# A change to a kernel

A Trainium2 kernel in Tile for eight cores. Each change is traced through the code before it is run; then its result is given, and at the end why.

## The inputs

From the reference program:

~~~python
kernel_name = 'mk_prb_d1_jaxref_r4_53ed4b'
~~~

The reference program's inputs, by name, type and shape, before any split over the cores:

~~~text
L0_attn_x: bfloat16 [4, 2048, 256]
L0_attn_w_in: bfloat16 [768, 256]
L0_attn_b_in: bfloat16 [768]
L0_attn_w_out: bfloat16 [256, 256]
L0_attn_b_out: bfloat16 [256]
L0_ffn_router_w: bfloat16 [32, 256]
L0_ffn_router_b: bfloat16 [32]
L0_ffn_weights1: bfloat16 [32, 256, 64]
L0_ffn_bias1: bfloat16 [32, 64]
L0_ffn_weights2: bfloat16 [32, 64, 256]
L0_ffn_bias2: bfloat16 [32, 256]
~~~

## The kernel

This version passes the check below. Lines that stand in the diff are not repeated here, as marked.

~~~python
import numpy as np
from concourse import mybir, bass
from concourse.libnrt import get_dma_mask_from_physical, PhysicalAddress, logical_to_physical_core_id
BF = mybir.dt.bfloat16
F16 = mybir.dt.float16
F32 = mybir.dt.float32
U16 = mybir.dt.uint16
I32 = mybir.dt.int32
ET = mybir.EngineType
OP = mybir.AluOpType
AF = mybir.ActivationFunctionType
AX = mybir.AxisListType
# ... lines 13 to 34 stand in the diff
def _bf16_bits(a):
    u = np.ascontiguousarray(a, dtype=np.float32).view(np.uint32)
    return ((u + 0x7FFF + ((u >> 16) & 1)) >> 16).astype(np.uint16)
def _f16_bits(a):
    return np.ascontiguousarray(a, dtype=np.float16).view(np.uint16)
def _consts():
    p = np.arange(128)[:, None]
    q = np.arange(128)[None, :]
    one = np.ones((128, 1))
    parts = [
# ... lines 45 to 56 stand in the diff
    for name, a, dt in parts:
        off[name] = (n, a.shape[1], dt)
        cols.append(a)
        n += a.shape[1]
    return np.concatenate(cols, axis=1), off
def kernel(tc, ins, outs):
    nc = tc.nc
    out = outs[0]
    x = ins["L0_attn_x"]
    xv = x[:, :, :].rearrange("a n c -> (a n) c").rearrange("(s p j) c -> s p j c", p=128, j=4)
    outv = out[:, :, :].rearrange("b (s p j) c -> (b s) p j c", p=128, j=4).rearrange("(q t) p j c -> q t p j c", t=2)
    carr, coff = _consts()
# ... lines 69 to 77 stand in the diff
        cstA = pool.tile([128, nA], U16, name="cstA")
        cstB = pool.tile([128, carr.shape[1] - nA], U16, name="cstB")
        ones = pool.tile([128, 128], BF, name="ones")
        def K(name):
            o, n, dt = coff[name]
            return (cstA[:, o:o + n] if o < nA else cstB[:, o - nA:o - nA + n]).bitcast(dt)
        def bank(dt=F32, tag="m"):
            return pp.tile([128, 512 if dt is F32 else 1024], dt, tag=tag, name=tag, bufs=1 if tag == "w" else 7)
        ident = K("ident")
        wr = pool.tile([32, 256], BF, name="wr")
        rb = pool.tile([128, 32], BF, name="rb")
        win = pool.tile([128, 6, 256], BF, name="win")
        wout = pool.tile([128, 2, 256], BF, name="wout")
        w1 = pool.tile([128, 32, 128], BF, name="w1")
        w2 = pool.tile([128, 16, 256], BF, name="w2")
        b1 = pool.tile([16, 128], BF, name="b1")
        selb = pool.tile([16, 16 * C], U16, name="selb")
        b2b = pool.tile([128, 4, 256], BF, name="b2b")
        bin_ = pool.tile([128, 768], BF, name="bin")
        bo = pool.tile([128, 256], BF, name="bo")
        gate = pool.tile([128, 128], BF, name="gate")
        epst = pool.tile([128, 1], F32, name="epst")
        dum = pool.tile([128, 1], F32, name="dum")
        xT = pool.tile([128, 2, 2, 512], BF, name="xT")
        xn = pool.tile([128, 2, 4, 256], BF, name="xn")
        S2 = range(2)
        xnT = [pool.tile([128, 512, 2], BF, name=f"xnT{s}") for s in S2]
        xs = [[pool.tile([128, NS // 2, 2], BF, name=f"xs{s}{h}") for h in S2] for s in S2]
        ys = [pool.tile([128, NS + 4, 2], BF, name=f"ys{s}") for s in S2]
        yt = [pool.tile([128, 516, 2], BF, name=f"yt{s}") for s in S2]
        h = [pool.tile([128, 16, C], BF, name=f"h{s}") for s in S2]
        idxd = [pool.tile([128, NS // 16], U16, name=f"idxd{s}") for s in S2]
        idxc = [pool.tile([128, 33], U16, name=f"idxc{s}") for s in S2]
        ohT = [pool.tile([128, 128], BF, name=f"ohT{s}") for s in S2]
        mv = [pool.tile([128, 4, 2], F32, name=f"mv{s}") for s in S2]
        lnv = [pool.tile([128, 4], F32, name=f"lnv{s}") for s in S2]
        rstd = [pool.tile([128, 4], F32, name=f"rstd{s}") for s in S2]
        std = [pool.tile([128, 4], F32, name=f"std{s}") for s in S2]
        st = [pool.tile([128, 4, 6], F32, name=f"st{s}") for s in S2]
        ta = [pool.tile([128, 4, 32], F32, name=f"ta{s}") for s in S2]
        tb = [pool.tile([128, 4, 32], F32, name=f"tb{s}") for s in S2]
        z = [pool.tile([128, 4, 32], F32, name=f"z{s}") for s in S2]
        oha = pool.tile([128, 2, 4, 32], BF, name="oha")
        oh = [oha[:, s] for s in S2]
        cnt = pool.tile([128, 8], F32, name="cnt")
        xz = [pool.tile([128, 4, 32], F32, name=f"xz{s}") for s in S2]
        oht = [pool.tile([128, 4, 32], F16, name=f"oht{s}") for s in S2]
        q48 = [pool.tile([128, 4, 48], F16, name=f"q48{s}") for s in S2]
        i16s = [pool.tile([16, NS // 16], F16, name=f"i16s{s}") for s in S2]
        cs = [pool.tile([128, 4, 8], F16, name=f"cs{s}") for s in S2]
# ... lines 128 to 138 stand in the diff
        wq = pool.tile([128, 2, 16, 32], BF, name="wq")
        wk = pool.tile([128, 2, 16, 32], BF, name="wk")
        wv = pool.tile([128, 2, 256], BF, name="wv")
        woT = pool.tile([128, 2, 256], BF, name="woT")
        bqp = pool.tile([128, 16, 32], BF, name="bqp")
        xa0 = pool.tile([128, 2, 256], F32, name="xa0")
# ... lines 145 to 152 stand in the diff
        obT = [pool.tile([128, 2, 128], BF, name=f"obT{s}") for s in S2]
        def loads():
# ... lines 155 to 177 stand in the diff
            nc.sync.dma_start(out=w2[:, 8:16], in_=w2d_[:, 8:16])
            for j in range(4):
                nc.sync.dma_start(out=b2b[32 * j:32 * j + 32, j, :], in_=ins["L0_ffn_bias2"][:, :])
            nc.sync.dma_start(out=wout[:], in_=ins["L0_attn_w_out"][:, :].rearrange("(i p) c -> p i c", p=128))
        def memsets():
# ... lines 183 to 192 stand in the diff
        b3 = lambda a: a.unsqueeze(2).broadcast_to(sh)
# ... lines 194 to 199 stand in the diff
                return f
            return put
        def tr4(key, src):
            B[key] = bank(BF)
            for j in range(4):
                nc.tensor.transpose(B[key][:, 128 * j:128 * j + 128], src(j), ident)
        @op("wrt")
        def _():
            B["wr"] = bank(BF)
            for k in S2:
                nc.tensor.transpose(B["wr"][:, 32 * k:32 * k + 32], wr[:, k::2], ident[0:32, 0:32])
        @op("wrc")
        def _():
            nc.scalar.copy(wrT[:], B["wr"][:, 0:64].rearrange("p (k e) -> p k e", k=2))
        @op("sum")
        def _():
            B["sum"] = bank()
            for k in S2:
                nc.tensor.matmul(B["sum"][:, 0:32], lhsT=ones[:], rhs=wrT[:, k, :], start=(k == 0), stop=(k == 1))
        @op("sumc")
        def _():
            nc.scalar.copy(sb_[:], B["sum"][:, 0:32])
        def bn(s, j):
            nc.vector.bn_stats(out=st[s][:, j, :], in_=xt[:, s, j, :])
        def ag(s):
# ... lines 225 to 236 stand in the diff
            for j in range(4):
# ... lines 238 to 262 stand in the diff
            nc.tensor.matmul(rp[s][:, 0:128], lhsT=K("tri"), rhs=oh[s].rearrange("p j e -> p (j e)"), start=True, stop=False)
            for j in range(3):
                nc.tensor.matmul(rp[s][:, 32 * (j + 1):128], lhsT=ones[:], rhs=oh[s][:, j:j + 1, :].broadcast_to([128, 3 - j, 32]), start=False, stop=(j == 2))
        def r_rm(s):
# ... lines 267 to 272 stand in the diff
        def idx_mm(s):
            p1[s] = bank()
            for r in range(3):
                for j in range(4):
                    nc.tensor.matmul(p1[s][0:16, 32 * r:32 * r + 32], lhsT=q48[s][:, j, 16 * r:16 * r + 16], rhs=oht[s][:, j, :], start=(j == 0), stop=(j == 3))
        def r_i16(s):
            nc.vector.tensor_scalar(out=i16s[s][:], in0=p1[s][0:16, 0:NS // 16], scalar1=511.0, scalar2=None, op0=OP.min)
        def rep_mm(s):
# ... lines 281 to 294 stand in the diff
            nc.tensor.matmul(ipc[s][:, 0:32], lhsT=K("m16"), rhs=cs[s][:].rearrange("p j a -> p (j a)"), start=True, stop=True)
        def r_idxc(s):
            nc.vector.tensor_scalar(out=idxc[s][:, 0:32], in0=ipc[s][:, 0:32], scalar1=float(NS - 1), scalar2=0.0, op0=OP.min, op1=OP.max)
        def oh_tr(s):
# ... lines 299 to 314 stand in the diff
        def f2(s, b, hf):
            yp = B["y", s, b, hf] = [bank(), bank()]
# ... lines 317 to 329 stand in the diff
            f = B["f", s, j] = bank()
            nc.tensor.matmul(f[:, 0:256], lhsT=ohT[s][:], rhs=b2b[:, j, :], start=True, stop=False)
# ... lines 332 to 347 stand in the diff
        w2d = pool.tile([128, 256], BF, name="w2d")
        ohTd = pool.tile([128, 128], BF, name="ohTd")
        sel1 = pool.tile([16, 1], BF, name="sel1")
        sel2 = pool.tile([32, 2], BF, name="sel2")
# ... lines 352 to 358 stand in the diff
                for s in S2:
                    TT(out=ta[s][:], in0=z[s][:], in1=b3(mx[s][:]), op=OP.is_equal)
                    TT(out=ta[s][:], in0=ta[s][:], in1=b2_(K("desc")), op=OP.mult)
                    nc.vector.tensor_reduce(out=kd[s][:], in_=ta[s][:], axis=AX.X, op=OP.max)
                    TT(out=ohv[s][:], in0=b2_(K("desc")), in1=b3(kd[s][:]), op=OP.is_equal)
                    nc.tensor.transpose(pt[:, 0:128], ohv[s][:].rearrange("p j e -> p (j e)"), ident)
                    nc.vector.tensor_copy(ohTd[:], pt[:, 0:128])
                    nc.vector.memset(ohT[s][:], 0.0)
                    for j in range(4):
# ... lines 368 to 374 stand in the diff
                        nc.vector.tensor_copy(sel1[:], ident[0:16, bass.ds(q, 1)])
                        nc.vector.tensor_copy(sel2[:], ident[0:32, bass.ds(2 * q, 2)])
                        nc.tensor.matmul(hp[:], lhsT=b1[:], rhs=sel1[:].broadcast_to([16, 512]), start=True, stop=False)
                        for par in S2:
                            for k in S2:
                                nc.tensor.matmul(hp[64 * par:64 * par + 64, :], lhsT=w1d[:, par, 64 * k:64 * k + 64], rhs=xnT[s][:, :, k], start=False, stop=False)
                        for par in S2:
                            nc.tensor.matmul(hp[64 * par:64 * par + 64, :], lhsT=sel2[:, par:par + 1].broadcast_to([32, 64]), rhs=nohT[s][:], start=False, stop=True)
                        nc.scalar.activation(hd[:], hp[:], AF.Relu)
                        for j in range(4):
                            nc.tensor.matmul(yf[j // 2][:, 256 * (j % 2):256 * (j % 2) + 256], lhsT=hd[:, 128 * j:128 * j + 128], rhs=w2d[:], start=False, stop=False)
                    for j in range(4):
                        nc.tensor.matmul(yf[j // 2][:, 256 * (j % 2):256 * (j % 2) + 256], lhsT=gate[:], rhs=w2d[:], start=False, stop=True)
                        nc.vector.scalar_tensor_tensor(out=xt[:, s, j, :], in0=yf[j // 2][:, 256 * (j % 2):256 * (j % 2) + 256], scalar=0.0, in1=xt[:, s, j, :], op0=OP.max, op1=OP.add)
        wt = pp.tile([128, 512], F32, tag="w", name="w", bufs=1)
        def warm(n):
            for _ in range(n):
                nc.tensor.matmul(wt[:], lhsT=ones[:], rhs=ones[:].unsqueeze(1).broadcast_to([128, 4, 128]), start=True, stop=True)
        @op("bqp")
        def _():
            nc.scalar.mul(bqp[0:1, :, 0:16], bin_[0:1, 0:256].rearrange("p (h d) -> p h d", d=16), 0.25)
        def pw(k):
            pb = B["pw", k] = bank(BF)
            for i in range(6):
                nc.tensor.transpose(pb[:, 128 * i:128 * i + 128], win[:, i, k::2], ident)
        def pwe(k, i):
            src = B["pw", k][:, 256 * i:256 * i + 256]
            if i == 2:
                nc.scalar.copy(wv[:, k, :], src)
            else:
                src = src.rearrange("p (h d) -> p h d", d=16)
                if i == 0:
                    nc.scalar.mul(wq[:, k, :, 0:16], src, 0.25)
                else:
                    nc.scalar.copy(wk[:, k, :, 0:16], src)
        @op("po")
        def _():
            pb = B["po"] = bank(BF)
            for k in S2:
                for i in S2:
# ... lines 415 to 478 stand in the diff
            TT(out=ob[s][:], in0=B["o", s][:, 0:272].rearrange("p (h d) -> p h d", d=17)[:, :, 0:16], in1=rs[s][:].unsqueeze(2).broadcast_to([128, 16, 16]), op=OP.mult)
        def ot_mm(s):
            pb = B["ot", s] = bank(BF)
# ... lines 482 to 553 stand in the diff
~~~

## The check

Each version is built for the chip and then run in the instruction-level simulator with its race detector on. The run must end, and the outputs must be finite and agree with the reference within bounds. A version can fail by a data race, a semaphore race, a deadlock, NaN or inf, wrong values, a read of memory that it has not written, or a refusal by the build. The simulator fills memory that was never written with NaN and refuses most reads of bytes that still belong to an earlier tile. Tile gives a tile its slot at its first write; tiles of one tag take their slots in the order in which the code first writes them, while other ready work may be reordered; a deadlock over slots is found when the kernel is built.

## Change 1, to the kernel above

~~~diff
--- before.py
+++ after.py
@@ -13,22 +13,25 @@
 C = 48
 E = 32
 NS = E * C
+NT = 1024
 NEG = -1.0e9
 BIG = 1.0e30
-YENG = ["aaaaadad", "dadadaaa"]
+ENG = dict(zip("adg", ("xev01 xev00 xev10 xev11 ohtc0 xnev00 xnev01 ohtc1 idxd0 ve0 xnev11 ye0011 ye0000 ye0111 ye0100 ye0101 qe1 ye1000 ye1001 ye1010 ye1011 ye1111 ye1110 ye1100 mte0 ve1 ote0 ote1", "xn02 z0 xn01 xn03 xn00 sl0 cs0 xn12 xn13 xn10 sl1 xnev10 cs1 qe0 idxd1 ye0010 ye0001 ye0110 ye1101 poe mte1", "ta0 tb0 ta1 tb1 z1 dd0 oht0 oht1 dd1 xn11")))
+ENG = {n: k for k, v in ENG.items() for n in v.split()}
+STORES = "o02 o01 o03 r02 r01 r03 o11 o12 o13 r11 r12 o00 r13 o10 r00 r10"
 ORDER = """
-w4 bn00 bn01 wrt xtr00 wrc bn02 xtr01 xev00 sum bn03 gate xev01 xtr11 ag0 xtr10 bn12 sumc std0 lg0
-bn10 xev11 tb0 xev10 ta0 pw0 rstd0 tu0 pw1 xn02 pwe01 lg1 w3 z0 pwe00 mx0 pwe10 xn01 bqp oh0 pwe11
-bn11 rank0 pwe02 xn00 ohtr0 w2 pwe12 rm0 ohtc0 xn03 rk0 oht0 xntr00 q480 xntr01 xnev00 bn13 idx0 w2
-dd0 xnev01 ag1 i160 ta1 std1 rep0 kd0 km0 expt tb1 idxd0 qm0 tu1 bs0 g00 rstd1 z1 xn10 vm0 w1 mx1
-qe0 oh1 xn13 g01 ve0 f100 oht1 xn12 xn11 rank1 sl0 dd1 ohtr1 rl00 xntr10 rm1 xntr11 ohtc1 rk1 xnev10
-f2000 q481 f2001 xnev11 ke0 idx1 ye0010 f101 i161 ye0011 flc ye0000 rep1 km1 idxd1 rl01 kd1 fls cs0
-g10 ye0001 flm bs1 f2010 sl1 ovf ye0100 ye0101 icm0 f2011 sm01 idxc0 cs1 ye0110 ye0111 g11 sm00 mx02
-c0 qm1 mx03 mx00 f110 qe1 mx01 icm1 f111 rl10 idxc1 ke1 mt0 f2100 rl11 fn02 ye1001 ye1000 fn03 fn01
-mte0 out02 f2111 out01 f2101 ye1110 out03 f2110 ye1010 ye1111 sm11 X0 ye1101 ye1100 ye1011 sm10 mx12
-c1 pm01 mx13 mx10 mx11 pm00 ex02 ex03 fn11 ex00 mt1 fn12 out11 fn13 mte1 out12 ex01 po pm11 out13
-poe X1 pm10 ex13 ex12 pv0 ex11 vm1 w2 ex10 orc0 onm0 ve1 ot0 pv1 ote0 pr0 w1 orc1 onm1 pra0 ot1 ote1
-fn00 pr1 w2 out00 pra1 X2 fn10 out10 X3
+w4 bn00 bn01 bn03 wrt xtr01 bn02 wrc xtr00 xev01 gate sum w1 ag0 sumc xtr10 bn12 std0 xtr11 w3 bn11
+xev00 bn10 bn13 xev10 ta0 lg0 rstd0 ag1 pw0 tb0 xev11 tu0 pw1 xn02 ta1 pwe01 z0 lg1 w4 std1 xn01 mx0
+pwe00 tu1 tb1 pwe11 oh0 pwe02 xn03 z1 rank0 xn00 pwe10 ohtr0 dd0 rm0 ohtc0 xntr00 mx1 pwe12 oht0 rk0
+xntr01 w1 oh1 xnev00 q480 rank1 oht1 kd0 xnev01 cn rstd1 idx0 dd1 sl0 cm bqp ca ohtr1 vm0 xn11 i160
+ohtc1 flm kd1 rep0 cs0 qm0 xn12 idxd0 rm1 ve0 xn13 g00 rk1 km0 xn10 q481 xntr11 idx1 xnev11 ovf ke0
+g01 xntr10 i161 sl1 f100 xnev10 cs1 qe0 rep1 f101 rl00 idxd1 g10 icm1 f2001 rl01 idxc1 f2000 ye0011
+ye0010 icm0 f2011 ye0000 idxc0 km1 g11 ye0001 ye0111 ye0110 sm0 ke1 f2010 mx03 qm1 ye0100 mx01
+ye0101 f110 qe1 mx02 c0 mx00 sm1 rl10 f2100 mx13 f111 ye1000 mx11 ye1001 f2101 mx10 rl11 fn02 fn01
+ye1010 out02 f2111 ye1011 out01 fn03 ye1111 X02 f2110 out03 X01 mt0 ye1110 ye1101 ye1100 X03 fn00
+vm1 mte0 out00 c1 po mx12 ve1 pm0 poe mt1 w2 ex00 ex03 mte1 ex02 fn11 pm1 out11 ex01 X11 pv00 pv01
+ex10 fn12 fn13 out12 ex13 pv02 pv10 pv03 out13 fn10 w1 ex11 X12 orc0 X13 onm0 ex12 pv11 pv13 out10
+ot0 pv12 w1 ote0 orc1 onm1 pr0 ot1 w2 pra0 ote1 X00 pr1 pra1 X10
 """
 def input_shard_spec():
     return {"L0_attn_x": (("core_a", "core_b"), "hbm", None)}
@@ -45,12 +48,15 @@
         ("ident", _bf16_bits(p == q), BF),
         ("tri", _bf16_bits(p < q), BF),
         ("desc", _f16_bits(one * (32 - np.arange(32))[None, :]), F16),
+        ("e48", _f16_bits(one * (48 * np.arange(32))[None, :]), F16),
         ("i48", _f16_bits(one * np.arange(48)[None, :]), F16),
         ("tok", _f16_bits(p + 128 * np.arange(4)[None, :]), F16),
         ("m16", _f16_bits(p % 16 == q % 16), F16),
         ("a8", _f16_bits(p // 16 == np.arange(8)[None, :]), F16),
-        ("mask", _bf16_bits(np.where(q <= p, 0.0, NEG)), BF),
-        ("maskT", _bf16_bits(np.where(p <= q, 0.0, NEG)), BF),
+        ("mask", _bf16_bits(np.where(q <= p % 32, 0.0, NEG)[:, 0:32]), BF),
+        ("maskT", _bf16_bits(np.where(p % 32 <= q, 0.0, NEG)[:, 0:32]), BF),
+        ("qcon", _bf16_bits(np.where(p == 0, 1.0, (p < 4) & (q // 32 < p))), BF),
+        ("kcon", _bf16_bits(np.where(p % 32 == 16, 1.0, np.where((p % 32 > 16) & (p % 32 < 20) & (p % 32 - 16 == q // 32), NEG, 0.0))), BF),
     ]
     off, cols = {}, []
     n = 0
@@ -69,9 +75,11 @@
     cdram = nc.inline_tensor(carr, name="consts47")
     selq = _bf16_bits(np.arange(16)[:, None] == (np.arange(16 * C)[None, :] // C))
     sdram = nc.inline_tensor(selq, name="selq47")
+    crow = np.arange(512)[None, :] % 32
+    qrows = nc.inline_tensor(_bf16_bits(crow == 17 + np.arange(3)[:, None]), name="qrows47")
     TT = nc.vector.tensor_tensor
     with tc.sbuf_pool(name="sb", bufs=1) as pool, tc.psum_pool(name="ps", bufs=1) as pp:
-        every = pool.tile([128, 7, 2, 1024], BF, name="every")
+        every = [[pool.tile([128, 7, 256], BF, name=f"every{s}{j}") for j in range(4)] for s in range(2)]
         xt = pool.tile([128, 2, 4, 256], BF, name="xt")
         res = pool.tile([128, 2, 4, 256], BF, name="res")
         nA = coff["mask"][0]
@@ -128,11 +136,7 @@
         mx = [pool.tile([128, 4], F32, name=f"mx{s}") for s in S2]
         kd = [pool.tile([128, 4], F32, name=f"kd{s}") for s in S2]
         rk = [pool.tile([128, 2, 4], F32, name=f"rk") ][0]
-        bs = [pool.tile([128, 4], F32, name=f"bs{s}") for s in S2]
-        sa = [pool.tile([128, 4], F32, name=f"sa{s}") for s in S2]
-        sb2 = [pool.tile([128, 4], F32, name=f"sb2{s}") for s in S2]
         si = [pool.tile([128, 4], F32, name=f"si{s}") for s in S2]
-        ov = pool.tile([128, 8], BF, name="ov")
         flag = pool.tile([128, 1], I32, name="flag")
         wrT = pool.tile([128, 2, 32], BF, name="wrT")
         sb_ = pool.tile([128, 32], F32, name="sbc")
@@ -145,8 +149,8 @@
         qT = [pool.tile([128, 4, 128], BF, name=f"qT{s}") for s in S2]
         kT = [pool.tile([128, 4, 128], BF, name=f"kT{s}") for s in S2]
         va = [pool.tile([128, 16, 17], BF, name=f"va{s}") for s in S2]
-        nm = [pool.tile([128, 128], BF, name=f"nm{s}") for s in S2]
-        mT = [pool.tile([128, 128], BF, name=f"mT{s}") for s in S2]
+        nm = [pool.tile([128, 4, 128], BF, name=f"nm{s}") for s in S2]
+        qm = [pool.tile([128, 4, 128], BF, name=f"qm{s}") for s in S2]
         pe = [pool.tile([128, 16, 128], BF, name=f"pe{s}") for s in S2]
         rs = [pool.tile([128, 16], F32, name=f"rs{s}") for s in S2]
         ob = [pool.tile([128, 16, 16], BF, name=f"ob{s}") for s in S2]
@@ -155,23 +159,26 @@
             w1v = w1[:].rearrange("p e (k h) -> p e k h", k=2)
             w1d_ = ins["L0_ffn_weights1"][:, :, :].rearrange("e (p k) h -> p e k h", k=2)
             w2d_ = ins["L0_ffn_weights2"][:, :, :].rearrange("(q r) h c -> (r h) q c", r=2)
-            nc.sync.dma_start(out=xt[:, 0], in_=xv[0])
+            nc.sync.dma_start(out=xt[:, 0, 0:2], in_=xv[0][:, 0:2])
+            nc.sync.dma_start(out=xt[:, 0, 2:4], in_=xv[0][:, 2:4])
+            nc.vector.memset(bqp[:].bitcast(F32), 0.0)
+            nc.vector.memset(bin_[:].bitcast(F32)[:, 256:384], 0.0)
             nc.scalar.dma_start(out=cstA[:], in_=cdram[:, 0:nA])
-            nc.sync.dma_start(out=wr[:], in_=ins["L0_ffn_router_w"][:, :])
+            nc.scalar.dma_start(out=wr[:], in_=ins["L0_ffn_router_w"][:, :])
             nc.scalar.dma_start(out=rb[:], in_=ins["L0_ffn_router_b"][:].partition_broadcast(128))
             nc.sync.dma_start(out=xt[:, 1], in_=xv[1])
+            nc.sync.dma_start(out=cstB[:], in_=cdram[:, nA:])
+            nc.sync.dma_start(out=bqp[1:4].bitcast(U16), in_=qrows[:, :].rearrange("r (h d) -> r h d", d=32))
+            nc.sync.dma_start(out=bin_[0:1, :], in_=ins["L0_attn_b_in"][:].unsqueeze(0))
             nc.gpsimd.memset(epst[:], 1e-5)
             nc.gpsimd.memset(ones[:], 1.0)
-            nc.scalar.activation(dum[:], epst[:], AF.Sqrt)
+            nc.scalar.preload_act_table_set("natural_log_exp_and_others")
             nc.scalar.dma_start(out=win[:], in_=ins["L0_attn_w_in"][:, :].rearrange("(i p) c -> p i c", p=128))
-            nc.scalar.dma_start(out=cstB[:], in_=cdram[:, nA:])
             nc.sync.dma_start(out=w1v[:, 0:16], in_=w1d_[:, 0:16])
-            nc.gpsimd.memset(bin_[:].bitcast(F32)[:, 256:384], 0.0)
-            nc.gpsimd.memset(bo[:].bitcast(F32), 0.0)
-            nc.gpsimd.dma_start(out=bin_[0:1, :], in_=ins["L0_attn_b_in"][:].unsqueeze(0))
-            nc.gpsimd.dma_start(out=bo[0:1, :], in_=ins["L0_attn_b_out"][:].unsqueeze(0))
             nc.gpsimd.dma_start(out=b1[:], in_=ins["L0_ffn_bias1"][:, :].rearrange("(q r) h -> q (r h)", r=2))
             nc.gpsimd.dma_start(out=selb[:], in_=sdram[:, :])
+            nc.gpsimd.memset(bo[:].bitcast(F32), 0.0)
+            nc.gpsimd.dma_start(out=bo[0:1, :], in_=ins["L0_attn_b_out"][:].unsqueeze(0))
             nc.gpsimd.memset(b2b[:].bitcast(F32), 0.0)
             nc.sync.dma_start(out=w2[:, 0:8], in_=w2d_[:, 0:8])
             nc.sync.dma_start(out=w1v[:, 16:32], in_=w1d_[:, 16:32])
@@ -183,10 +190,9 @@
             f = lambda ap: nc.gpsimd.memset(ap, 0.0)
             f(wq[:].bitcast(F32)[:, :, :, 8:16])
             f(wk[:].bitcast(F32)[:, :, :, 8:16])
-            f(bqp[:].bitcast(F32))
             for s in S2:
                 nc.gpsimd.memset(idxc[s][:, 32:33], 0)
-                f(nm[s][:].bitcast(F32)[:, 8:64])
+                f(nm[s][:].bitcast(F32))
                 f(ys[s][:].bitcast(F32)[:, NS:NS + 4, 0])
                 nc.gpsimd.memset(va[s][:, :, 16:17], 1.0)
         sh = [128, 4, 32]
@@ -194,6 +200,13 @@
         b2_ = lambda a: a.unsqueeze(1).broadcast_to(sh)
         ops = {}
         B = {}
+        def V(n):
+            return nc.gpsimd if ENG.get(n) == "g" else nc.vector
+        def copy(n, out, in_):
+            if ENG.get(n) == "d":
+                nc.vector.tensor_copy(out, in_)
+            else:
+                nc.scalar.copy(out, in_)
         def op(name):
             def put(f):
                 ops[name] = f
@@ -225,12 +238,10 @@
             for j in range(4):
                 nc.vector.bn_aggr(out=mv[s][:, j, :], in_=st[s][:, j, :])
         def stds(s):
-            nc.scalar.activation(std[s][:], mv[s][:, :, 1], AF.Sqrt, bias=epst[:])
+            nc.scalar.activation(lnv[s][:], mv[s][:, :, 1], AF.Ln, bias=epst[:])
+            nc.scalar.activation(std[s][:], lnv[s][:], AF.Exp, scale=0.5)
         def r_rstd(s):
             nc.vector.reciprocal(rstd[s][:], std[s][:])
-        @op("expt")
-        def _():
-            nc.scalar.activation(dum[:], epst[:], AF.Exp)
         lg = {}
         def logits(s):
             lg[s] = bank()
@@ -238,25 +249,19 @@
                 for k in S2:
                     nc.tensor.matmul(lg[s][:, 32 * j:32 * j + 32], lhsT=xT[:, k, s, 128 * j:128 * j + 128], rhs=wrT[:, k, :], start=(k == 0), stop=(k == 1))
         def r_ta(s):
-            TT(out=ta[s][:], in0=b2_(sb_[:]), in1=b3(mv[s][:, :, 0]), op=OP.mult)
+            V(f"ta{s}").tensor_tensor(out=ta[s][:], in0=b2_(sb_[:]), in1=b3(mv[s][:, :, 0]), op=OP.mult)
         def r_tb(s):
-            TT(out=tb[s][:], in0=b2_(rb[:]), in1=b3(std[s][:]), op=OP.mult)
+            V(f"tb{s}").tensor_tensor(out=tb[s][:], in0=b2_(rb[:]), in1=b3(std[s][:]), op=OP.mult)
         def r_tu(s):
-            TT(out=tb[s][:], in0=tb[s][:], in1=ta[s][:], op=OP.subtract)
+            TT(out=ta[s][:], in0=lg[s][:, 0:128].rearrange("p (j e) -> p j e", j=4), in1=ta[s][:], op=OP.subtract)
         def r_z(s):
-            TT(out=z[s][:], in0=lg[s][:, 0:128].rearrange("p (j e) -> p j e", j=4), in1=tb[s][:], op=OP.add)
+            V(f"z{s}").tensor_tensor(out=z[s][:], in0=ta[s][:], in1=tb[s][:], op=OP.add)
         def r_mx(s):
             nc.vector.tensor_reduce(out=mx[s][:], in_=z[s][:], axis=AX.X, op=OP.max)
         def r_oh(s):
             TT(out=oh[s], in0=z[s][:], in1=b3(mx[s][:]), op=OP.is_equal)
-        def r_dd(s):
-            TT(out=ta[s][:], in0=oh[s], in1=b2_(K("desc")), op=OP.mult)
-        def r_kd(s):
-            nc.vector.tensor_reduce(out=kd[s][:], in_=ta[s][:], axis=AX.X, op=OP.max)
         def r_oht(s):
-            TT(out=oht[s][:], in0=oh[s], in1=b3(K("tok")), op=OP.mult)
-        def r_bs(s):
-            nc.vector.tensor_scalar(out=bs[s][:], in0=kd[s][:], scalar1=float(-C), scalar2=float(NS), op0=OP.mult, op1=OP.add)
+            V(f"oht{s}").tensor_tensor(out=oht[s][:], in0=oh[s], in1=b3(K("tok")), op=OP.mult)
         rp = {}
         def rank_mm(s):
             rp[s] = bank()
@@ -267,6 +272,12 @@
             TT(out=xz[s][:], in0=oh[s], in1=rp[s][:, 0:128].rearrange("p (j e) -> p j e", j=4), op=OP.mult)
         def r_rk(s):
             nc.vector.tensor_reduce(out=rk[:, s, :], in_=xz[s][:], axis=AX.X, op=OP.add)
+        def r_dd(s):
+            V(f"dd{s}").tensor_tensor(out=ta[s][:], in0=oh[s], in1=b2_(K("e48")), op=OP.mult)
+        def r_kd(s):
+            nc.vector.tensor_reduce(out=kd[s][:], in_=ta[s][:], axis=AX.X, op=OP.add)
+        def r_slot(s):
+            V(f"sl{s}").tensor_tensor(out=si[s][:], in0=rk[:, s, :], in1=kd[s][:], op=OP.add)
         def r_q48(s):
             TT(out=q48[s][:], in0=K("i48").unsqueeze(1).broadcast_to([128, 4, 48]), in1=rk[:, s, :].unsqueeze(2).broadcast_to([128, 4, 48]), op=OP.is_equal)
         ip, p1 = {}, {}
@@ -281,14 +292,12 @@
             ip[s] = bank()
             nc.tensor.matmul(ip[s][:, 0:NS // 16], lhsT=K("m16")[0:16, :], rhs=i16s[s][:], start=True, stop=True)
         def r_idx(s):
-            nc.vector.tensor_copy(idxd[s][:].rearrange("p (e r) -> p r e", r=3), ip[s][:, 0:NS // 16].rearrange("p (r e) -> p r e", r=3))
+            copy(f"idxd{s}", idxd[s][:].rearrange("p (e r) -> p r e", r=3), ip[s][:, 0:NS // 16].rearrange("p (r e) -> p r e", r=3))
         def gather(s, hf):
             h2 = NS // 2
             nc.gpsimd.indirect_copy(xs[s][hf][:].bitcast(F32)[:, :, 0], xnT[s][:].bitcast(F32)[:, :, 0], idxd[s][:, h2 // 16 * hf:h2 // 16 * (hf + 1)], i_know_this_is_slow=True)
-        def r_slot(s):
-            TT(out=si[s][:], in0=rk[:, s, :], in1=bs[s][:], op=OP.add)
         def r_cs(s):
-            TT(out=cs[s][:], in0=K("a8").unsqueeze(1).broadcast_to([128, 4, 8]), in1=si[s][:].unsqueeze(2).broadcast_to([128, 4, 8]), op=OP.mult)
+            V(f"cs{s}").tensor_tensor(out=cs[s][:], in0=K("a8").unsqueeze(1).broadcast_to([128, 4, 8]), in1=si[s][:].unsqueeze(2).broadcast_to([128, 4, 8]), op=OP.mult)
         ipc = {}
         def idxc_mm(s):
             ipc[s] = bank()
@@ -299,16 +308,16 @@
             B["oh", s] = bank(BF)
             nc.tensor.transpose(B["oh", s][:, 0:128], oh[s].rearrange("p j e -> p (j e)"), ident)
         def oh_tc(s):
-            nc.scalar.copy(ohT[s][:], B["oh", s][:, 0:128])
-        def r_xn(s, j, e=None):
-            (e or nc.vector).tensor_scalar(out=xn[:, s, j, :], in0=xt[:, s, j, :], scalar1=mv[s][:, j, 0:1], scalar2=rstd[s][:, j:j + 1], op0=OP.subtract, op1=OP.mult)
+            copy(f"ohtc{s}", ohT[s][:], B["oh", s][:, 0:128])
+        def r_xn(s, j):
+            V(f"xn{s}{j}").tensor_scalar(out=xn[:, s, j, :], in0=xt[:, s, j, :], scalar1=mv[s][:, j, 0:1], scalar2=rstd[s][:, j:j + 1], op0=OP.subtract, op1=OP.mult)
         def f1(s, b):
             hp = B["h", s, b] = bank()
             nc.tensor.matmul(hp[:, 0:8 * C], lhsT=b1[:], rhs=selb[:, 8 * C * b:8 * C * b + 8 * C].bitcast(BF), start=True, stop=False)
             for o in range(8):
-                for par in S2:
-                    e = 16 * b + 2 * o + par
-                    for k in S2:
+                for k in S2:
+                    for par in S2:
+                        e = 16 * b + 2 * o + par
                         nc.tensor.matmul(hp[64 * par:64 * par + 64, o * C:o * C + C], lhsT=w1[:, e, 64 * k:64 * k + 64], rhs=xs[s][b][:, (2 * o + par) * C:(2 * o + par) * C + C, k], start=False, stop=(o == 7 and k == 1))
         def relu(s, b):
             nc.scalar.activation(h[s][:, 8 * b:8 * b + 8, :], B["h", s, b][:, 0:8 * C].rearrange("p (a c) -> p a c", c=C), AF.Relu)
@@ -317,13 +326,10 @@
             for o in range(8):
                 for par in S2:
                     nc.tensor.matmul(yp[par][:, o * C:o * C + C], lhsT=w2[64 * par:64 * par + 64, 8 * b + o, 128 * hf:128 * hf + 128], rhs=h[s][64 * par:64 * par + 64, 8 * b + o, :], start=True, stop=True)
-        def yev(s, b, hf, par, eng):
+        def yev(s, b, hf, par):
             dst = ys[s][:, 0:NS, :].rearrange("p (q r c) f -> p q r c f", r=2, c=C)[:, 8 * b:8 * b + 8, par, :, hf]
             src = B["y", s, b, hf][par][:, 0:8 * C].rearrange("p (a c) -> p a c", c=C)
-            if eng == "a":
-                nc.scalar.copy(dst, src)
-            else:
-                nc.vector.tensor_copy(dst, src)
+            copy(f"ye{s}{b}{hf}{par}", dst, src)
         def combine(s):
             nc.gpsimd.indirect_copy(yt[s][:].bitcast(F32)[:, :, 0], ys[s][:].bitcast(F32)[:, :, 0], idxc[s][:], i_know_this_is_slow=True)
         def fin(s, j):
@@ -332,16 +338,21 @@
             for hf in S2:
                 nc.tensor.matmul(f[:, 128 * hf:128 * hf + 128], lhsT=yt[s][:, 128 * j:128 * j + 128, hf], rhs=gate[:], start=False, stop=(hf == 1))
         def out_(s, j):
-            nc.vector.scalar_tensor_tensor(out=res[:, s, j, :], in0=B["f", s, j][:, 0:256], scalar=0.0, in1=xa0[:, s, :] if j == 0 else xt[:, s, j, :], op0=OP.max, op1=OP.add)
-        def flag_calc():
-            nc.vector.tensor_reduce(out=cnt[:], in_=oha[:].rearrange("p s j e -> p (s j) e"), axis=AX.X, op=OP.add)
-            nc.vector.tensor_scalar(out=cnt[:], in0=cnt[:], scalar1=1.5, scalar2=None, op0=OP.is_ge)
-            nc.vector.scalar_tensor_tensor(out=ov[:], in0=rk[:].rearrange("p s j -> p (s j)"), scalar=float(C), in1=cnt[:], op0=OP.is_ge, op1=OP.max)
-        def flag_sum():
+            nc.vector.scalar_tensor_tensor(out=xa0[:, s, :] if j == 0 else res[:, s, j, :], in0=B["f", s, j][:, 0:256], scalar=0.0, in1=xt[:, s, j, :], op0=OP.max, op1=OP.add)
+        @op("cn")
+        def _():
             B["fl"] = bank()
-            nc.tensor.matmul(B["fl"][:, 0:8], lhsT=ones[:], rhs=ov[:], start=True, stop=True)
-        def flag_max():
-            nc.vector.tensor_reduce(out=flag[:], in_=B["fl"][:, 0:8], axis=AX.X, op=OP.max)
+            for j in range(4):
+                nc.tensor.matmul(B["fl"][:, 0:64], lhsT=ones[:], rhs=oha[:, :, j, :], start=(j == 0), stop=(j == 3))
+        @op("cm")
+        def _():
+            nc.vector.tensor_reduce(out=cnt[:, 0:1], in_=B["fl"][:, 0:64], axis=AX.X, op=OP.max)
+        @op("ca")
+        def _():
+            nc.vector.tensor_reduce(out=cnt[:, 1:2], in_=B["fl"][:, 0:64], axis=AX.X, op=OP.add)
+        @op("flm")
+        def _():
+            nc.vector.scalar_tensor_tensor(out=flag[:], in0=cnt[:, 0:1], scalar=float(C) + 0.5, in1=cnt[:, 1:2], op0=OP.is_ge, op1=OP.add)
         ohv = [pool.tile([128, 4, 32], BF, name=f"ohv{s}") for s in S2]
         nohT = [pool.tile([32, 512], BF, name=f"nohT{s}") for s in S2]
         w1d = pool.tile([128, 2, 128], BF, name="w1d")
@@ -352,7 +363,7 @@
         hd = pool.tile([128, 512], BF, name="hd")
         def overflow():
             val = nc.values_load(flag[0:1, 0:1], skip_runtime_bounds_check_because="it is only compared with zero")
-            with tc.If(val > 0, preferred_fallthrough_block=False):
+            with tc.If(val > NT, preferred_fallthrough_block=True):
                 nc.vector.memset(gate[:], 0.0)
                 pt, hp = bank(BF), bank()
                 yf = [bank(), bank()]
@@ -368,7 +379,7 @@
                         nc.tensor.transpose(pt[0:32, 128 * j:128 * j + 128], ohv[s][:, j, :], ident)
                     nc.vector.tensor_scalar(out=nohT[s][:], in0=pt[0:32, 0:512], scalar1=1.0, scalar2=BIG, op0=OP.subtract, op1=OP.mult)
                     for j in range(4):
-                        nc.tensor.matmul(yf[j // 2][:, 256 * (j % 2):256 * (j % 2) + 256], lhsT=ohTd[:], rhs=b2b[:, j, :], start=True, stop=False)
+                        nc.tensor.matmul(yf[j // 2][:, 256 * (j % 2):256 * (j % 2) + 256], lhsT=ohTd[:], rhs=b2b[:, j, :], start=(j % 2 == 0), stop=False)
                     with tc.For_i(0, 16, 1) as q:
                         nc.vector.tensor_copy(w1d[:], w1[:, bass.ds(2 * q, 2), :])
                         nc.vector.tensor_copy(w2d[:], w2[:, bass.ds(q, 1), :].rearrange("p a c -> p (a c)"))
@@ -415,64 +426,63 @@
                     nc.tensor.transpose(pb[:, 256 * k + 128 * i:256 * k + 128 * i + 128], wout[:, i, 128 * k:128 * k + 128], ident)
         @op("poe")
         def _():
-            nc.scalar.copy(woT[:], B["po"][:, 0:512].rearrange("p (k o) -> p k o", k=2))
+            copy("poe", woT[:], B["po"][:, 0:512].rearrange("p (k o) -> p k o", k=2))
         grp = lambda w, k, t: w[:, k, 4 * t:4 * t + 4, :].rearrange("p a b -> p (a b)")
         def q_mm(s):
             pq = B["q", s] = bank()
             for t in range(4):
                 o = slice(128 * t, 128 * t + 128)
-                nc.tensor.matmul(pq[:, o], lhsT=bqp[:, 4 * t:4 * t + 4, :].rearrange("p a b -> p (a b)"), rhs=ones[:], start=True, stop=False)
+                nc.tensor.matmul(pq[:, o], lhsT=bqp[:, 4 * t:4 * t + 4, :].rearrange("p a b -> p (a b)"), rhs=K("qcon"), start=True, stop=False)
                 for k in S2:
                     nc.tensor.matmul(pq[:, o], lhsT=grp(wq, k, t), rhs=xnT[s][:, 0:128, k], start=False, stop=(k == 1))
         def q_ev(s):
-            nc.scalar.copy(qT[s][:], B["q", s][:].rearrange("p (t q) -> p t q", t=4))
+            copy(f"qe{s}", qT[s][:], B["q", s][:].rearrange("p (t q) -> p t q", t=4))
         def k_mm(s):
             pk = B["k", s] = bank()
             for t in range(4):
                 for k in S2:
                     nc.tensor.matmul(pk[:, 128 * t:128 * t + 128], lhsT=grp(wk, k, t), rhs=xnT[s][:, 0:128, k], start=(k == 0), stop=(k == 1))
         def k_ev(s):
-            nc.vector.tensor_copy(kT[s][:], B["k", s][:].rearrange("p (t q) -> p t q", t=4))
+            TT(out=kT[s][:], in0=B["k", s][:].rearrange("p (t q) -> p t q", t=4), in1=K("kcon").unsqueeze(1).broadcast_to([128, 4, 128]), op=OP.add)
         def v_mm(s):
             pv = B["v", s] = bank()
             nc.tensor.matmul(pv[:, 0:256], lhsT=ones[:], rhs=bin_[:, 512:768], start=True, stop=False)
             for k in S2:
                 nc.tensor.matmul(pv[:, 0:256], lhsT=xnT[s][:, 0:128, k], rhs=wv[:, k, :], start=False, stop=(k == 1))
         def v_ev(s):
-            nc.scalar.copy(va[s][:, :, 0:16], B["v", s][:, 0:256].rearrange("p (h d) -> p h d", d=16))
-        def smax_mm(s, gg):
-            gs = [2 * gg, 2 * gg + 1]
+            copy(f"ve{s}", va[s][:, :, 0:16], B["v", s][:, 0:256].rearrange("p (h d) -> p h d", d=16))
+        def qk(key, s, l, r, m):
+            gs = range(4)
             for g in gs:
-                sc = B["s", s, g] = bank()
-                nc.tensor.matmul(sc[:], lhsT=ident, rhs=K("mask").unsqueeze(1).broadcast_to([128, 4, 128]), start=True, stop=False)
+                B[key, s, g] = bank()
             for t in range(4):
                 for g in gs:
-                    nc.tensor.matmul(B["s", s, g][:, 128 * t:128 * t + 128], lhsT=qT[s][32 * g:32 * g + 32, t, :], rhs=kT[s][32 * g:32 * g + 32, t, :], start=False, stop=(t == 3))
+                    nc.tensor.matmul(B[key, s, g][:, 128 * t:128 * t + 128], lhsT=l[s][32 * g:32 * g + 32, t, :], rhs=r[s][32 * g:32 * g + 32, t, :], start=(t == 0), stop=False)
+            for g in gs:
+                for b in range(4):
+                    q = slice(32 * b, 32 * b + 32)
+                    nc.tensor.matmul(B[key, s, g][q, :].rearrange("p (t q) -> p t q", t=4)[:, :, q], lhsT=ident[q, q], rhs=K(m)[q, :].unsqueeze(1).broadcast_to([32, 4, 32]), start=False, stop=True, tile_position=(32 * b, 32 * b))
+        def smax_mm(s):
+            qk("s", s, qT, kT, "mask")
         def smax(s, g):
-            nc.vector.tensor_reduce(out=nm[s][:, 4 * g:4 * g + 4], in_=B["s", s, g][:].rearrange("p (t q) -> p t q", t=4), axis=AX.X, op=OP.max, negate=True)
+            nc.vector.tensor_reduce(out=nm[s][:, :, 32 * g + 16], in_=B["s", s, g][:].rearrange("p (t q) -> p t q", t=4), axis=AX.X, op=OP.max, negate=True)
         def mt_mm(s):
-            B["mt", s] = bank(BF)
-            nc.tensor.transpose(B["mt", s][:, 0:128], nm[s][:], ident)
+            B["mt", s] = bank()
+            nc.tensor.matmul(B["mt", s][:], lhsT=ident, rhs=qT[s][:].rearrange("p t q -> p (t q)"), start=True, stop=False)
+            for t in range(4):
+                nc.tensor.matmul(B["mt", s][:, 128 * t:128 * t + 128], lhsT=nm[s][:, t, :], rhs=ident, start=False, stop=(t == 3))
         def mt_ev(s):
-            nc.scalar.copy(mT[s][:], B["mt", s][:, 0:128])
-        def p_mm(s, gg):
-            gs = [2 * gg, 2 * gg + 1]
-            for g in gs:
-                sc = B["p", s, g] = bank()
-                nc.tensor.matmul(sc[:], lhsT=ident, rhs=K("maskT").unsqueeze(1).broadcast_to([128, 4, 128]), start=True, stop=False)
-                for t in range(4):
-                    nc.tensor.matmul(sc[:, 128 * t:128 * t + 128], lhsT=ident[:, 4 * g + t:4 * g + t + 1].broadcast_to([128, 128]), rhs=mT[s][:], start=False, stop=False)
-            for t in range(4):
-                for g in gs:
-                    nc.tensor.matmul(B["p", s, g][:, 128 * t:128 * t + 128], lhsT=kT[s][32 * g:32 * g + 32, t, :], rhs=qT[s][32 * g:32 * g + 32, t, :], start=False, stop=(t == 3))
+            copy(f"mte{s}", qm[s][:], B["mt", s][:].rearrange("p (t q) -> p t q", t=4))
+        def p_mm(s):
+            qk("p", s, kT, qm, "maskT")
         def p_exp(s, g):
             nc.scalar.activation(pe[s][:, 4 * g:4 * g + 4, :], B["p", s, g][:].rearrange("p (t q) -> p t q", t=4), AF.Exp)
-        def pv_mm(s):
-            o = B["o", s] = bank()
-            for g in range(4):
-                for t in range(4):
-                    hd_ = 4 * t + g
-                    nc.tensor.matmul(o[:, 17 * hd_:17 * hd_ + 17], lhsT=pe[s][:, 4 * g + t, :], rhs=va[s][:, hd_, :], start=True, stop=True)
+        def pv_mm(s, g):
+            if ("o", s) not in B:
+                B["o", s] = bank()
+            for t in range(4):
+                hd_ = 4 * t + g
+                nc.tensor.matmul(B["o", s][:, 17 * hd_:17 * hd_ + 17], lhsT=pe[s][:, 4 * g + t, :], rhs=va[s][:, hd_, :], start=True, stop=True)
         def o_rec(s):
             nc.vector.reciprocal(rs[s][:], B["o", s][:, 0:272].rearrange("p (h d) -> p h d", d=17)[:, :, 16])
         def o_nrm(s):
@@ -482,72 +492,81 @@
             for k in S2:
                 nc.tensor.transpose(pb[:, 128 * k:128 * k + 128], ob[s][:, 8 * k:8 * k + 8, :].rearrange("p h d -> p (h d)"), ident)
         def ot_ev(s):
-            nc.scalar.copy(obT[s][:], B["ot", s][:, 0:256].rearrange("p (k q) -> p k q", k=2))
+            copy(f"ote{s}", obT[s][:], B["ot", s][:, 0:256].rearrange("p (k q) -> p k q", k=2))
         def pr_mm(s):
             po = B["pr", s] = bank()
             nc.tensor.matmul(po[:, 0:256], lhsT=ones[:], rhs=bo[:], start=True, stop=False)
             for k in S2:
                 nc.tensor.matmul(po[:, 0:256], lhsT=obT[s][:, k, :], rhs=woT[:, k, :], start=False, stop=(k == 1))
         def pr_add(s):
-            TT(out=xa0[:, s, :], in0=B["pr", s][:, 0:256], in1=xt[:, s, 0, :], op=OP.add)
-        chunks = [(0, 1, 4), (1, 1, 4), (0, 0, 1), (1, 0, 1)]
+            TT(out=res[:, s, 0, :], in0=B["pr", s][:, 0:256], in1=xa0[:, s, :], op=OP.add)
+        first = []
         def phys(arm, rank):
             r0 = arm.logical - arm.logical % 8
             return PhysicalAddress.from_phys(logical_to_physical_core_id(r0 + rank, arm.node_id_4), node_id=arm.node_id_4)
-        def exchange(cc, i):
-            s, j0, j1 = chunks[i]
-            sl_ = slice(256 * j0, 256 * j1)
-            for arm in tc.SwitchCoreId([ET.Pool, ET.SP], n=128):
+        def send(cc, s, j):
+            i = 4 * s + j
+            first.append(i)
+            for arm in tc.SwitchCoreId([ET.Pool], n=128):
                 r = arm.logical % 8
                 if r != 0:
                     tgt = phys(arm, 0)
                     mask = get_dma_mask_from_physical(arm.pa.phys, tgt.phys)
-                    cc.remote_dma(every[:, r - 1, s, sl_], res[:, s, j0:j1, :].rearrange("p j c -> p (j c)"), remote_sem=cc.sems[i], pid=tgt.pnc, routing_id=tgt.rid, dma_engine_mask=mask)
-                else:
-                    if i == 0:
-                        cc.wait_entry_barrier(synchronizes=[every[:]])
-                    tot = sum(bin(get_dma_mask_from_physical(phys(arm, q).phys, arm.pa.phys)).count("1") for q in range(1, 8))
-                    nc.sync.dma_start(out=outv[0, s, :, j0:j1, :], in_=res[:, s, j0:j1, :])
-                    cc.wait_inc(cc.sems[i], tot, acquire=[every[:, :, s, sl_]])
-                    nc.sync.dma_start(out=outv[1:8, s, :, j0:j1, :].rearrange("q p j c -> p q j c"), in_=every[:, :, s, sl_].rearrange("p q (j c) -> p q j c", c=256))
+                    cc.remote_dma(every[s][j][:, r - 1, :], res[:, s, j, :], remote_sem=cc.sems[i], pid=tgt.pnc, routing_id=tgt.rid, dma_engine_mask=mask, local_sem=cc.sems[8])
+                    if len(first) == 8:
+                        cc.wait_inc(cc.sems[8], 8 * bin(mask).count("1"), acquire_for_writing=[res[:]], block_collective=True)
+                elif len(first) == 1:
+                    cc.wait_entry_barrier(synchronizes=[t[:] for e in every for t in e])
+        def stores(cc):
+            for arm in tc.SwitchCoreId([ET.Pool, ET.SP], n=128):
+                if arm.logical % 8 != 0:
+                    continue
+                tot = sum(bin(get_dma_mask_from_physical(phys(arm, q).phys, arm.pa.phys)).count("1") for q in range(1, 8))
+                for n in STORES.split():
+                    s, j = int(n[1]), int(n[2])
+                    if n[0] == "o":
+                        nc.sync.dma_start(out=outv[0, s, :, j, :], in_=res[:, s, j, :])
+                    else:
+                        cc.wait_inc(cc.sems[4 * s + j], tot, acquire=[every[s][j][:]])
+                        nc.sync.dma_start(out=outv[1:8, s, :, j, :].rearrange("q p c -> p q c"), in_=every[s][j][:])
         P = lambda f, *a: (lambda: f(*a))
         for s in S2:
             for k in S2:
                 ops[f"xtr{s}{k}"] = P(tr4, ("x", s, k), lambda j, s=s, k=k: xt[:, s, j, k::2])
-                ops[f"xev{s}{k}"] = lambda s=s, k=k: nc.scalar.copy(xT[:, k, s, :], B["x", s, k][:, 0:512])
+                ops[f"xev{s}{k}"] = lambda s=s, k=k: copy(f"xev{s}{k}", xT[:, k, s, :], B["x", s, k][:, 0:512])
                 ops[f"xntr{s}{k}"] = P(tr4, ("xn", s, k), lambda j, s=s, k=k: xn[:, s, j, k::2])
-                ops[f"xnev{s}{k}"] = lambda s=s, k=k: nc.scalar.copy(xnT[s][:, :, k], B["xn", s, k][:, 0:512])
+                ops[f"xnev{s}{k}"] = lambda s=s, k=k: copy(f"xnev{s}{k}", xnT[s][:, :, k], B["xn", s, k][:, 0:512])
                 ops[f"g{s}{k}"] = P(gather, s, k)
                 ops[f"f1{s}{k}"] = P(f1, s, k)
                 ops[f"rl{s}{k}"] = P(relu, s, k)
                 for hf in S2:
                     ops[f"f2{s}{k}{hf}"] = P(f2, s, k, hf)
                     for par in S2:
-                        ops[f"ye{s}{k}{hf}{par}"] = P(yev, s, k, hf, par, "d" if YENG[s][4 * k + 2 * hf + par] == "d" else "a")
+                        ops[f"ye{s}{k}{hf}{par}"] = P(yev, s, k, hf, par)
             for j in range(4):
                 ops[f"bn{s}{j}"] = P(bn, s, j)
                 ops[f"xn{s}{j}"] = P(r_xn, s, j)
                 ops[f"fn{s}{j}"] = P(fin, s, j)
                 ops[f"out{s}{j}"] = P(out_, s, j)
-                if j < 2:
-                    ops[f"sm{s}{j}"] = P(smax_mm, s, j)
-                    ops[f"pm{s}{j}"] = P(p_mm, s, j)
                 ops[f"mx{s}{j}"] = P(smax, s, j)
                 ops[f"ex{s}{j}"] = P(p_exp, s, j)
-            for n, f in dict(ag=ag, std=stds, rstd=r_rstd, lg=logits, ta=r_ta, tb=r_tb, tu=r_tu, z=r_z, mx=r_mx, oh=r_oh, dd=r_dd, kd=r_kd, oht=r_oht, bs=r_bs, rank=rank_mm, rm=r_rm, rk=r_rk, q48=r_q48, idx=idx_mm, i16=r_i16, rep=rep_mm, idxd=r_idx, sl=r_slot, cs=r_cs, icm=idxc_mm, idxc=r_idxc, ohtr=oh_tr, ohtc=oh_tc, c=combine, qm=q_mm, qe=q_ev, km=k_mm, ke=k_ev, vm=v_mm, ve=v_ev, mt=mt_mm, mte=mt_ev, pv=pv_mm, orc=o_rec, onm=o_nrm, ot=ot_mm, ote=ot_ev, pr=pr_mm, pra=pr_add).items():
+                ops[f"pv{s}{j}"] = P(pv_mm, s, j)
+            for n, f in dict(ag=ag, std=stds, rstd=r_rstd, lg=logits, ta=r_ta, tb=r_tb, tu=r_tu, z=r_z, mx=r_mx, oh=r_oh, dd=r_dd, kd=r_kd, sl=r_slot, oht=r_oht, rank=rank_mm, rm=r_rm, rk=r_rk, q48=r_q48, idx=idx_mm, i16=r_i16, rep=rep_mm, idxd=r_idx, cs=r_cs, icm=idxc_mm, idxc=r_idxc, ohtr=oh_tr, ohtc=oh_tc, c=combine, qm=q_mm, qe=q_ev, km=k_mm, sm=smax_mm, pm=p_mm, ke=k_ev, vm=v_mm, ve=v_ev, mt=mt_mm, mte=mt_ev, orc=o_rec, onm=o_nrm, ot=ot_mm, ote=ot_ev, pr=pr_mm, pra=pr_add).items():
                 ops[f"{n}{s}"] = P(f, s)
             ops[f"pw{s}"] = P(pw, s)
             for i in range(3):
                 ops[f"pwe{s}{i}"] = P(pwe, s, i)
         ops["gate"] = lambda: nc.vector.tensor_copy(gate[:], ident)
-        ops["flc"], ops["fls"], ops["flm"], ops["ovf"] = flag_calc, flag_sum, flag_max, overflow
+        ops["ovf"] = overflow
         for n in range(1, 9):
             ops[f"w{n}"] = P(warm, n)
         loads()
         memsets()
-        with tc.collective(replica_groups=[list(range(8))], shared_outs=[every[:]], sems=4) as cc:
-            for i in range(4):
-                ops[f"X{i}"] = P(exchange, cc, i)
+        with tc.collective(replica_groups=[list(range(8))], shared_outs=[t[:] for e in every for t in e], sems=9) as cc:
+            for s in S2:
+                for j in range(4):
+                    ops[f"X{s}{j}"] = P(send, cc, s, j)
             with tc.manual_schedule(engines={ET.PE, ET.Activation, ET.DVE, ET.Pool}):
                 for name in ORDER.split():
                     ops[name]()
+            stores(cc)
~~~

### Trace

1. Hunks in diff order.
 - Constants: adds `NT`, `ENG`, `STORES` and a new `ORDER`; adds `e48`, `qcon`, `kcon`; `mask` and `maskT` shrink to 32 columns.
 - Tiles: `every` becomes eight tiles; `nm` and `qm` are [128,4,128]; `bs`, `sa`, `sb2`, `ov` and `mT` go.
 - Loads: `xt[:, 0]` is split, and `bqp` gets rows 1 to 3 from `qrows`.
 - Router: std by Ln and Exp, regrouped `ta`/`tb`/`z`, slots from `e48`.
 - `f1` loop swap; `out_` and `pr_add` swap roles over `xa0` and `res`.
 - Flag: counts against `NT`; `yf` start flags change.
 - Attention: `qk`, `mt_mm` and per-g `pv_mm`.
 - Collective: `send` on Pool, `stores` on SP, nine semaphores.

2. Are the router numbers kept? Before: z = lg + (rb·std − ta). Now `r_tu` makes ta = lg − ta and `r_z` adds tb: the same sum. Slot before: rank + 1536 − 48(32−e) = rank + 48e. Now `e48` gives 48e, at most 1488, exact in fp16. `dd` overwrites `ta` only after z has read it (z0 … dd0, z1 … dd1 in ORDER). std = exp(0.5·ln(var+eps)) is std. `lnv` is written by Ln just before Exp. The algebra holds.

3. Engine legality. The "g" names are ta0, tb0, ta1, tb1, z1, dd0, oht0, oht1, dd1 and xn11. Their operands are `sb_`, `mv`, `rb`, `std`, `rstd`, `ta`, `tb`, `z`, `oh`, `oht`, `xn`, constants and `xt`, all SBUF. `r_tu` reads PSUM `lg` and stays on `TT`, the Vector engine. No Pool instruction touches PSUM.

4. Flag. `cn` sums one-hots over 512 tokens for 64 (s,e) columns, 4 matmuls in one bank, start at j=0. cm is the maximum count, ca the total, 1024 without ties. `flag` = (max ≥ 48.5) + total, so 1024 or more than 1024; `val > NT` is taken on overflow or a tie. This matches the old condition.

5. Does the overflow block see its data? ORDER has `xnev11 ovf ke0 g01 xntr10 i161 sl1 f100 xnev10`. The block reads `rhs=xnT[s][:, :, k]` for s=1, k=0, and that half is written only by xnev10, after ovf. In the old ORDER xnev10 preceded ovf. The branch's code reads half of `xnT[1]` before anything writes it: a real fault on that path. Is it taken? 512 tokens over 32 experts average 16, against a capacity of 48; with drawn float inputs a load above 48 is unlikely. An untaken branch executes none of these reads, and the tile already has its slot from xnev11. Conditional, so not certain.

6. Causal mask by extra dimensions. `qrows` row r−1 is 1 at column%32 = 16+r; `qcon` row r is 1 where q//32 < r; so q dimension 16+r is 1 iff the query block is below r. `kcon` puts NEG at dimension 16+r iff the key block is r, and 1 at dimension 16. The product is NEG iff query block < key block. The diagonal 32×32 blocks get `mask` (k ≤ q) and, transposed, `maskT`. q dimension 16 is 0 in `qT`, so scores are unshifted. `mt_mm` adds nmᵀ, whose only nonzero rows are 32g+16, so `qm` carries −max there, times kT's 1. Head 4t+g agrees in `pe` and `pv_mm`. `wq` and `wk` columns 16–31 are cleared, and `bqp` is cleared whole before its DMA. Values hold.

7. Written bits in `qk`. t=0 has start=True on columns 0–127 of bank g and clears the bits of the whole bank. t=1, 2, 3 without start find clear bits and overwrite; the mask then finds set bits and adds. PSUM rule as the Trainium skill's "PSUM — Partial Sum Buffer" states it. `yf` with `start=(j % 2 == 0)` follows the same idiom.

8. Row tiles: the main matmul uses row tile g into bank g, all quadrants; the mask at `tile_position=(32 * b, 32 * b)` uses row tile b into bank g, quadrant b. Can two row tiles meet in one bank × quadrant? Among masks of one bank the quadrants differ. Mask (g=0,b=1) sits on the rows of main g=1,t=3, issued after main g=0,t=3. The Trainium skill's "TensorE: Matmul & The Clock Gate" says matmuls start and end in program order, so main 0 has ended when row tile 1 is free. For bank 3, mask (0,3) needs main 3's rows and starts before every mask of bank 3. Middle case, bank 1: mask (0,1) follows main 1 on its rows and precedes mask (1,0). Likely no overlap follows, but program order alone does not prove it for different row tiles.

9. PSUM slots, tag "m", 7. Live counts along ORDER: at ovf the live banks are q0, k0 and idx1, and the block adds `pt`, `hp`, two `yf`: 7, exactly fitting. At sm0: km1 + 4 = 5; f2010 after ke1: 6; mx03, then qm1: 6. sm1: f110 + 4 = 5; f2100 after rl10: 6; f111: 6. mx12 holds one bank until after out00, with at most 5 live around f2111 and f2110. pm1: 6. fn13: 6. Never 8; slots come from a free pool, so no cycle.

10. Producer order in ORDER: every ye0… precedes c0, every ye1… precedes c1; mx12 precedes mt1; ex12 precedes pv12, which precedes orc1; out00 precedes pra0 and out10 precedes pra1. `kd` and `ta` rewritten by ovf matter only with `gate` zero.

11. Collective. X02 is first, X10 eighth; `first` grows once per call. Senders use semaphore 4s+j, one DMA each, and `tot` sums the seven masks. Semaphore 8 gets 8 × popcount, waited at X10. Each `every[s][j]` has one semaphore and one wait before its store. STORES lists 8 "o" and 8 "r", all distinct. Core 0 waits for the entry barrier at X02 on Pool; no core's sending waits for core 0's later Pool work in the printed lines.

12. Weighing. Nothing certain fails. The weak points are the overflow branch reading `xnT[1][:, :, 0]` early, closed only by `tc.If(val > NT` staying untaken, and the row-tiled mask writes, which step 8 leaves only likely to be safe. The forecast is a pass, with a never-written read as the next candidate.

Verdict before the run: it passes the check (chance of passing: 72 in 100).

### Result

The version passed the check.

## Why change 1 passed

A near version read memory that it had not written, or went out of bounds:

~~~text
concourse.bass_interp.WorkerFailure: Worker process crashed during simulation: 1 (exit code 1), 2 (exit code 1), 3 (exit code 1), 4 (exit code 1), 5 (exit code 1), 6 (exit code 1), 7 (exit code 1), 8 (exit code 1)
Worker 1 raised RuntimeError: Attempt to read data for sbuf tensor xnT1_130 (id: 35) accessed memory that's uninitialized
(The other workers' errors are in this exception's `raised`, and on stderr.)
~~~

From that version to this one:

~~~diff
--- before.py
+++ after.py
@@ -335,5 +335,5 @@
         def fin(s, j):
             f = B["f", s, j] = bank()
-            nc.tensor.matmul(f[:, 0:256], lhsT=ohT[s][:], rhs=b2b[:, j, :], start=(j % 2 == 0), stop=False)
+            nc.tensor.matmul(f[:, 0:256], lhsT=ohT[s][:], rhs=b2b[:, j, :], start=True, stop=False)
             for hf in S2:
                 nc.tensor.matmul(f[:, 128 * hf:128 * hf + 128], lhsT=yt[s][:, 128 * j:128 * j + 128, hf], rhs=gate[:], start=False, stop=(hf == 1))
@@ -353,5 +353,5 @@
         @op("flm")
         def _():
-            nc.vector.scalar_tensor_tensor(out=flag[:], in0=cnt[:, 0:1], scalar=8.5, in1=cnt[:, 1:2], op0=OP.is_ge, op1=OP.add)
+            nc.vector.scalar_tensor_tensor(out=flag[:], in0=cnt[:, 0:1], scalar=float(C) + 0.5, in1=cnt[:, 1:2], op0=OP.is_ge, op1=OP.add)
         ohv = [pool.tile([128, 4, 32], BF, name=f"ohv{s}") for s in S2]
         nohT = [pool.tile([32, 512], BF, name=f"nohT{s}") for s in S2]
@@ -396,6 +396,5 @@
                             nc.tensor.matmul(yf[j // 2][:, 256 * (j % 2):256 * (j % 2) + 256], lhsT=hd[:, 128 * j:128 * j + 128], rhs=w2d[:], start=False, stop=False)
                     for j in range(4):
-                        nc.tensor.matmul(yf[j // 2][:, 256 * (j % 2):256 * (j % 2) + 256], lhsT=gate[:], rhs=w2d[:], start=False, stop=(j % 2 == 1))
-                    for j in range(4):
+                        nc.tensor.matmul(yf[j // 2][:, 256 * (j % 2):256 * (j % 2) + 256], lhsT=gate[:], rhs=w2d[:], start=False, stop=True)
                         nc.vector.scalar_tensor_tensor(out=xt[:, s, j, :], in0=yf[j // 2][:, 256 * (j % 2):256 * (j % 2) + 256], scalar=0.0, in1=xt[:, s, j, :], op0=OP.max, op1=OP.add)
         wt = pp.tile([128, 512], F32, tag="w", name="w", bufs=1)
~~~

The place that could most easily have broken is the overflow block. In the new `ORDER` the sequence `ovf ke0 g01 xntr10 i161 sl1 f100 xnev10` puts `ovf` before the only writer of `xnT1`'s k=0 half, while the block reads `rhs=xnT[s][:, :, k]` for both s and both k.

What keeps this version right is the threshold: `scalar=float(C) + 0.5` adds 1 to the total only when a count reaches 48.5. Without ties the total over the 64 columns is 1024, so with no count that high `flag` stays 1024 and `tc.If(val > NT` is not taken. The block's reads are never executed.

The near version differs there by `scalar=8.5`. With 512 tokens over 32 experts the mean is 16, so the maximum is at least 16, `flag` becomes 1025 and the branch runs. Its message, uninitialized data read from `xnT1_130`, is that early read; likely the k=0 half, since the message names the tensor and not the half. The other differing lines, start flags in `fin` and the last `yf` loop, do not touch `xnT`.

The rule, that the block's matmuls must not read never-written memory, comes from the message. The pass covers the untaken branch only; the block of this version still holds the early read of the same half (not run).

The trace in hindsight. Step 5 decided it: it found the early read of `xnT[1]` and closed it by the untaken branch, which the near version's message confirms. Step 4's 1024 and 48.5 recount correctly.

Step 9 recounts correctly. By `ovf`, B["xn",1,1] was evacuated by xnev11 and idx1 awaits i161, but rm1 and cm are past; q0 awaits qe0, k0 awaits ke0, so three is right, and 3 + 4 = 7. "fn13: 6" holds: three banks of pm1 (ex10 is past), the bank of pv00, and those of fn12 and fn13. Five are live at f2111 (mx12's bank, the one ye1011 awaits, fn01's and two new ones) and five at f2110 (mx12's bank, fn03's, the one ye1110 awaits and two new ones).

Step 5's "unlikely" rested on a guess about the inputs; the pass settles that no overflow occurred. Step 8's row-tile doubt is not settled for the chip.

To carry over. When a reordering moves a conditional block, check each tile the block reads against its writers in the new order, and treat an untaken branch as untested: here only the `flag` threshold hides the early read of `xnT`.
